# A change to a kernel

A Trainium2 kernel in raw Bass. Each change is traced through the code before it is run; then its result is given, and at the end why.

## The inputs

From the reference program:

~~~python
kernel_name = 'mk_adaln_d1_jaxref_r4_52f4b9'
_drawn_inputs = setup_inputs
def setup_inputs(seed: int=0):
    np.random.seed(seed)
    _w = jnp.asarray
    def _L0_attn_setup():
        import jax, jax.numpy as jnp
        import numpy as np
        EPS = 1e-15
        HEAD_DIM = 32
        PAD_VAL = 1.0
        key = jax.random.key(seed)
        k1, k2, k3, k4 = jax.random.split(key, 4)
        B, N, C = (2, 1024, 512)
        s = 1.0 / np.sqrt(C).astype(np.float32)
        x = jax.random.normal(k1, (B, N, C), jnp.float32)
        w_qkv = jax.random.normal(k2, (3 * C, C), jnp.float32) * s
        w_proj = jax.random.normal(k3, (C, C), jnp.float32) * s
        b_proj = jax.random.normal(k4, (C,), jnp.float32) * 0.01
        return {'x': x, 'w_qkv': w_qkv, 'w_proj': w_proj, 'b_proj': b_proj}
    _L0_attn_in = _L0_attn_setup()
    def _L0_ffn_setup():
        import jax, jax.numpy as jnp
        import numpy as np
        TOP_K = 2
        key = jax.random.key(seed)
        ks = jax.random.split(key, 4)
        G, S, F, E, H = (4, 512, 512, 8, 512)
        return {'x': jax.random.normal(ks[0], (G, S, F), dtype=jnp.float32), 'router_logits': jax.random.normal(ks[1], (F, E), dtype=jnp.float32) * 0.02, 'gating_einsum': jax.random.normal(ks[2], (E, 2, H, F), dtype=jnp.float32) * 0.02, 'linear': jax.random.normal(ks[3], (E, H, F), dtype=jnp.float32) * 0.02, 'per_expert_scale': jnp.ones((E,), dtype=jnp.float32), 'router_scale': jnp.ones((F,), dtype=jnp.float32)}
    _L0_ffn_in = _L0_ffn_setup()
    _L0_c = _w((lambda *s: np.random.randn(*s).astype(np.float32) * 0.05)(2, 512))
    _L0_wmod = _w((lambda *s: np.random.randn(*s).astype(np.float32) * 0.05)(512, 6 * 512) * 512 ** (-0.5))
    _d = {'L0_attn_x': _L0_attn_in['x'], 'L0_attn_w_qkv': _L0_attn_in['w_qkv'], 'L0_attn_w_proj': _L0_attn_in['w_proj'], 'L0_attn_b_proj': _L0_attn_in['b_proj'], 'L0_ffn_router_logits': _L0_ffn_in['router_logits'], 'L0_ffn_gating_einsum': _L0_ffn_in['gating_einsum'], 'L0_ffn_linear': _L0_ffn_in['linear'], 'L0_ffn_per_expert_scale': _L0_ffn_in['per_expert_scale'], 'L0_ffn_router_scale': _L0_ffn_in['router_scale'], 'L0_c': _L0_c, 'L0_wmod': _L0_wmod}
    _x0 = _d['L0_attn_x']
    _d['L0_attn_x'] = jax.random.normal(jax.random.fold_in(jax.random.key(seed), 1), (2, 4096, 512), dtype=_x0.dtype)
    del _x0
    return _d
def setup_inputs(seed=0):
    import zlib
    import numpy as np
    out = dict(_drawn_inputs(seed))
    spreads = {'L0_ffn_per_expert_scale': (1.0, 0.6), 'L0_ffn_router_scale': (1.0, 0.6)}
    factors = {'L0_attn_w_qkv': 8.0,
     'L0_attn_w_proj': 7.993,
     'L0_attn_b_proj': 8.0,
     'L0_ffn_router_logits': 6.807,
     'L0_ffn_gating_einsum': 5.853,
     'L0_ffn_linear': 5.858,
     'L0_c': 4.628,
     'L0_wmod': 4.646}
    for name, (base, spread) in spreads.items():
        noise = np.random.default_rng([zlib.crc32(name.encode()), seed]).standard_normal(out[name].shape)
        drawn = base * np.exp(spread * noise) if base else spread * noise
        out[name] = jnp.asarray(drawn.astype(out[name].dtype))
    for name, factor in factors.items():
        out[name] = (out[name] * factor).astype(out[name].dtype)
    return out
~~~

## The kernel

This version passes the check below. Parts that the changes do not touch are left out, as marked.

~~~python
from contextlib import ExitStack
import numpy as np
import concourse.bass as bass
from concourse import mybir
F32 = mybir.dt.float32
F32R = mybir.dt.float32r
BF16 = mybir.dt.bfloat16
I32 = mybir.dt.int32
U32 = mybir.dt.uint32
ALU = mybir.AluOpType
ACT = mybir.ActivationFunctionType
AX = mybir.AxisListType
P = 128
B, S, C = 2, 4096, 512
E, H = 8, 512
HEAD = 32
NT = B * S
FC = C // P
GT = 512
TPG = GT // P
NG = NT // GT
GPB = NG // B
HG = C // P
# ... lines 24 to 28 left out
EW = FC * 2 * H + (H // P) * C
DOWN = FC * 2 * H
QW = 1536
QPE = EW // QW
CAP = NT + P
ROW = 528
W_AT, TOK_AT = C, C + E
META = 12
ITEMS = (2 * NT + E * (P - 1)) // P
RING = 4
SCAT = 16 * 2 * TPG
PASSES = ((0, 0), (0, 1), (1, 0))
def at_least(eng, sem, value):
    if isinstance(value, int) and value <= 0:
        return
    eng.wait_ge(sem, value)
# ... lines 45 to 59 stand in the diff
    mod_d = nc.dram_tensor("mod_rows", (B, 6 * C), F32, kind="Internal").ap()
    xs = nc.dram_tensor("expert_rows", (E * CAP + P, ROW), F32, kind="Internal").ap()
    keep, ph1, ph2, ph3 = ExitStack(), ExitStack(), ExitStack(), ExitStack()
    def sb(stack, name, shape, dt, side=None):
        return stack.enter_context(nc.sbuf_tensor(name, shape, dt, side=side) if side else nc.sbuf_tensor(name, shape, dt))
    def sem(name):
        return keep.enter_context(nc.semaphore(name))
    bank = [keep.enter_context(nc.psum_tensor(f"bank{i}", [P, 512], F32)) for i in range(8)]
    ident = sb(keep, "ident", [P, P], F32)
    before = sb(keep, "before", [P, P], BF16)
# ... lines 70 to 72 left out
    iota_e = sb(keep, "iota_e", [P, E], F32)
    list_at = sb(keep, "list_at", [P, E], F32)
    lane = sb(keep, "lane", [P, 1], F32)
    item_no = sb(keep, "item_no", [P, ITEMS], F32)
    modcol = sb(keep, "modcol", [P, 2 * FC * B], F32)
    modbc = sb(keep, "modbc", [P, B, 4, C], F32)
    bproj = sb(keep, "bproj", [P, C], F32)
    gab = sb(keep, "gab", [P, B, C], F32)
    wproj_f = sb(keep, "wproj_f", [P, FC, C], F32)
    kv = sb(keep, "kv", [P, B, HG, VW], F32)
    rw = sb(keep, "rw", [P, FC, E], F32)
    rscale = sb(keep, "rscale", [P, FC], F32)
    pes_bc = sb(keep, "pes_bc", [P, E], F32)
# ... lines 86 to 91 stand in the diff
    xg = sb(ph1, "xg", [P, TPG, C], F32)
    hf = [sb(ph1, f"hf{i}", [P, FC, P], F32) for i in range(2)]
    h_t = [[sb(ph1, f"h_t{i}_{k}", [P, FC, GT], F32R) for k in ("hi", "lo")] for i in range(2)]
    k_sb = [sb(ph1, f"k_sb{i}", [P, C], F32) for i in range(2)]
# ... lines 96 to 107 left out
    ve = sb(ph1, "ve", [P, TPG], F32)
    lnv = sb(ph1, "lnv", [P, TPG], F32)
    y0 = sb(ph1, "y0", [P, TPG], F32)
    nt1 = sb(ph1, "nt1", [P, TPG], F32)
    nt2 = sb(ph1, "nt2", [P, TPG], F32)
# ... lines 113 to 126 left out
    x1 = sb(ph2, "x1", [P, TPG, C], F32)
    lnt = [sb(ph2, f"lnt{i}", [P, C], F32) for i in range(2)]
    rows = [sb(ph2, f"rows{i}", [P, TPG, ROW], F32) for i in range(2)]
    qb_spare = [rows[0][:, t, 0:C] for t in range(TPG)]
    h2t = sb(ph2, "h2t", [P, TPG, C], F32)
    sq_out = sb(ph2, "sq_out", [P, C], F32)
    lg_t = sb(ph2, "lg_t", [E, GT], F32)
    ss = sb(ph2, "ss", [P, TPG], F32)
    st2 = sb(ph2, "st2", [P, TPG, 6], F32)
# ... lines 136 to 152 stand in the diff
    ph2.close()
    wbuf = sb(ph3, "wbuf", [P, 2 * 2 * EW], F32R)
    xrow = [sb(ph3, f"xrow{i}", [P, ROW], F32) for i in range(RING)]
    x_t = [sb(ph3, f"x_t_{k}", [P, C], F32R) for k in ("hi", "lo")]
# ... lines 157 to 170 left out
    Y_B, H2_B, RB_B, D_B, R_B = bank[0:2], bank[2:4], bank[4:6], bank[6], bank[7]
# ... lines 172 to 177 left out
    s_passed = sem("waits_passed")
    s_id, s_vset, s_cexp, s_silu, s_modpe, s_modrow, s_colpe, s_col = (
        sem("ident_ready"), sem("vector_setup"), sem("c_exp_ready"), sem("silu_ready"), sem("mod_product"),
        sem("mod_row_ready"), sem("mod_col_turned"), sem("mod_col_ready"))
    s_gab = sem("gab_ready")
    s_hi, s_lo, s_elo = sem("split_hi"), sem("qkv_split_lo"), sem("expert_split_lo")
    s_var, s_seed, s_z, s_ln = sem("var_ready"), sem("rstd_seed"), sem("z_ready"), sem("ln1_step")
    s_T, s_hf, s_hhi, s_hlo = sem("z_turned"), sem("h_ready"), sem("h_hi_ready"), sem("h_lo_ready")
    s_q, s_qe = sem("q_done"), sem("q_taken")
    s_k, s_v, s_ke, s_ve, s_vk, s_kv = sem("k_done"), sem("v_done"), sem("k_taken"), sem("v_taken"), sem("kv_done"), sem("kv_added")
    s_aln = sem("scalar_ln_step")
    s_prep, s_kvm, s_kvt, s_kvte, s_mp, s_mf, s_mhi, s_mlo, s_sel = (
        sem("prep_step"), sem("sums_ready"), sem("sums_turned"), sem("turned_sums_taken"), sem("kvp_done"),
        sem("kvp_ready"), sem("kvp_hi_ready"), sem("kvp_lo_ready"), sem("sel_ready"))
    s_q2, s_x2, s_x1st, s_ksum = sem("q_back"), sem("x_back"), sem("x1_stored"), sem("ksum_ready")
    s_den, s_dene, s_aden, s_rec0, s_recstep, s_rec, s_rechi, s_reclo, s_rb, s_on = (
# ... lines 194 to 206 stand in the diff
    s_o, s_cur, s_gb0, s_gbr, s_or, s_add = sem("down_done"), sem("cur_ready"), sem("gb0_ready"), sem("gb_rows_step"), sem("out_rows_ready"), sem("rows_added")
    def wait_apart(eng, sem, value):
        at_least(eng, sem, value)
        if not isinstance(value, int):
            eng.sem_inc(s_passed, 1)
    def group_rows(t, g):
        return t[bass.ds(g * GT, GT), :].rearrange("(t p) c -> p t c", p=P)
    def has(g, ahead):
        return not isinstance(g, int) or g + ahead < NG
# ... lines 216 to 232 left out
    assert GPB == 8
    def phase1_over(eng):
        eng.wait_ge(s_kv, 2 * NG)
        eng.wait_ge(s_qst, 16 * NG)
        eng.wait_ge(s_wst, 32 * E * QPE)
# ... lines 238 to 248 stand in the diff
        sp.dma_start(c_sb[:, :], c_t).then_inc(s_c, 16)
        sp.dma_start(xg[:, :, :], group_rows(x, 0)).then_inc(s_x, 16)
        def load_wmod(m):
            if m in (2, 3):
# ... lines 253 to 282 left out
        def group1(g, par, last=False):
# ... lines 284 to 312 left out
        sp.wait_ge(s_padi, 1)
        sp.dma_start(out[NT:NT + P, :], padrow[:, 0:C]).then_inc(s_zst, 16)
        sp.wait_ge(s_padi, 2)
        sp.dma_start(xs[E * CAP:E * CAP + P, :], padrow[:, :]).then_inc(s_zst, 16)
        def group2(g, par):
# ... lines 318 to 321 left out
            sp.dma_start(group_rows(out, g), x1[:, :, :]).then_inc(s_x1st, 16)
            if more:
                load_x(g + 2, par)
        run_groups2(sp, group2)
# ... lines 326 to 335 stand in the diff
                sp.wait_ge(s_xt, i - RING + 1)
                wait_apart(sp, s_meta, i - RING + 1)
            r = sp.value_load(tables[0:1, 0, bass.ds(i, 1)], min_val=0, max_val=E * CAP)
            sp.dma_start(xrow[at][:, :], xs[bass.ds(r, P), :]).then_inc(s_xr[at], 16)
        def next_weights(i):
            e = sp.value_load(tables[0:1, 1, bass.ds(i, 1)], min_val=0, max_val=E - 1)
            e_after = sp.value_load(tables[0:1, 1, bass.ds(i + 1, 1)], min_val=0, max_val=E - 1)
            of_e = sp.value_load(tables[0:1, 2, bass.ds(i, 1)], min_val=0, max_val=ITEMS)
            def piece(q):
# ... lines 345 to 365 stand in the diff
            next_weights(i - RING)
        first = RING + 1
        with sp.Fori(0, (ITEMS - first) // RING) as j:
            for u in range(RING):
                step(first + RING * j + u, (first + u) % RING)
# ... lines 371 to 374 left out
        sp.wait_ge(s_add, 16 * ITEMS)
    @block.gpsimd
    def _(pool):
# ... lines 378 to 435 left out
        def low_on(g, par, j):
            pool.wait_ge(s_onhi, HG * g + j + 1)
            pool.tensor_tensor(on[par][1][:, j, :], onf[j % 2][:, :], f32(on[par][0][:, j, :]), ALU.subtract).then_inc(s_onlo, 1)
# ... lines 439 to 447 left out
        def number_rows(g, par):
            if not isinstance(g, int) or g:
                wait_apart(pool, s_rowm, 2 * g)
            pool.tensor_copy(rows[par][:, :, TOK_AT].bitcast(I32), tok_no[:, :]).then_inc(s_rowm, 1)
            wait_apart(pool, s_rowm, 2 * g + 1)
            pool.tensor_scalar(tok_no[:, :], tok_no[:, :], float(GT), None, ALU.add).then_inc(s_rowm, 1)
        def scatter(g, par):
            at_least(pool, s_scat, SCAT * g)
            pool.wait_ge(s_dest, g + 1)
            wait_apart(pool, s_rowm, 2 * g + 1)
            for t in range(TPG):
                for k in range(2):
# ... lines 460 to 471 stand in the diff
                low_on(g + 1, 1 - par, 3)
            if not isinstance(g, int) or g:
                scatter(g - 1, 1 - par)
            number_rows(g, par)
        add_bias(0, 0)
# ... lines 477 to 487 stand in the diff
            wait_apart(pool, s_add, 16 * i)
            pool.indirect_dma_start(out=out, out_offset=bass.IndirectOffsetOnAxis(cur_tok[:, 0:1], 0), in_=orow[:, :],
                                    in_offset=None, compute_op=ALU.add).then_inc(s_add, 16)
        item(0)
        with pool.Fori(1, ITEMS) as i:
            item(i)
        pool.wait_ge(s_add, 16 * ITEMS)
    @block.scalar
    def _(act):
# ... lines 497 to 499 left out
        def split_hi(turn, half, dst):
            act.wait_ge(s_raw[half], 16 * (turn + 1))
            act.activation(dst, raw[:, half, :], ACT.Copy).then_inc(s_hi, 1)
# ... lines 503 to 523 left out
        def group1(g, par, last=False):
# ... lines 525 to 565 left out
        def on_hi(g, par, j):
            act.wait_ge(s_on, HG * g + j + 1)
            at_least(act, s_y, TPG * (g - 1))
            act.activation(on[par][0][:, j, :], onf[j % 2][:, :], ACT.Copy).then_inc(s_onhi, 1)
# ... lines 570 to 577 left out
        def square(g, t, par):
            act.wait_ge(s_h2, TPG * g + t + 1)
            at_least(act, s_sq, TPG * g + t)
            if t == 0:
                at_least(act, s_var3, g)
            act.activation(sq_out[:, :], rows[par][:, t, 0:C], ACT.Square, accum_out=ss[:, t:t + 1]).then_inc(s_sq, 1)
        def h2t_copy(g, t):
            act.wait_ge(s_h2t, TPG * g + t + 1)
            act.activation(h2t[:, t, :], H2_B[t % 2][:, :], ACT.Copy).then_inc(s_h2te, 1)
# ... lines 587 to 590 left out
        def rms_seed(g):
# ... lines 592 to 595 left out
            act.activation(y3[:, :], ln3[:, :], ACT.Exp, scale=-0.5).then_inc(s_seed3, 1)
            aln3.end()
        def exps(g):
            act.wait_ge(s_dl, g + 1)
            act.activation(ex[:, :, :], dl[:, :, :], ACT.Exp).then_inc(s_ex, 1)
        def group2(g, par):
            before_it = not isinstance(g, int) or g > 0
            if before_it:
                rms_seed(g - 1)
# ... lines 605 to 625 stand in the diff
            square(g, 2, par)
            square(g, 3, par)
        for b in range(B):
# ... lines 629 to 673 left out
    def _(dve):
        tt, ts, stt = dve.tensor_tensor, dve.tensor_scalar, dve.scalar_tensor_tensor
        dve.memset(kv[:, :, :, :], 0.0).then_inc(s_kv, NG)
# ... lines 677 to 682 left out
        dve.wait_ge(s_cexp, 1)
        setup.did(ts(c_exp[:, :], c_exp[:, :], 1.0, None, ALU.add))
        setup.settle()
# ... lines 686 to 692 stand in the diff
            for t in range(TPG):
                lns.did(dve.bn_stats(st[:, t, :], xg[:, t, :]))
            lns.settle(wait_apart)
            for t in range(TPG):
                lns.did(dve.bn_aggr(mv[:, t, :], st[:, t, :]))
# ... lines 698 to 718 stand in the diff
            at_least(dve, s_hlo, TPG * g + t - 1)
            for f in range(FC):
                at = f * B + batch_of(g)
                last = ts(hf[t % 2][:, f, :], T_B[t % 2][:, f * P:(f + 1) * P], modcol[:, bass.ds(FC * B + at, 1)],
                          modcol[:, bass.ds(at, 1)], ALU.mult, ALU.add)
# ... lines 724 to 726 left out
            tt(h_t[par][1][:, :, t * P:(t + 1) * P], hf[t % 2][:, :, :], f32(h_t[par][0][:, :, t * P:(t + 1) * P]), ALU.subtract).then_inc(s_hlo, 1)
        def split_lo(turn, half, hi, lo):
            dve.wait_ge(s_hi, 2 * turn + half + 1)
            dve.wait_ge(s_raw[half], 16 * (turn + 1))
            tt(lo, raw[:, half, :], f32(hi), ALU.subtract).then_inc(s_lo, 1)
# ... lines 732 to 760 left out
        def group1(g, par, last=False):
# ... lines 762 to 789 left out
        mask = headmask[:, :].unsqueeze(1).to_broadcast([P, HG, P])
# ... lines 791 to 811 left out
        def rec_lo(g):
            dve.wait_ge(s_rechi, g + 1)
            tt(rec_hl[1][:, :], rec[:, :], f32(rec_hl[0][:, :]), ALU.subtract).then_inc(s_reclo, 1)
        def divide(g, par, j):
            dve.wait_ge(s_rb, HG * g + j + 1)
            at_least(dve, s_onlo, HG * g + j - 1)
            tt(onf[j % 2][:, :], RB_B[j % 2][:, :], qb[par][:, j, :], ALU.mult).then_inc(s_on, 1)
        ksum_of(0)
        for b in range(B):
            for a in range(HG):
                dve.wait_ge(s_mp, HG * b + a + 1)
                at_least(dve, s_mlo, HG * (b - 1) + a + 1)
                tt(qb_spare[a][:, :], M_B[a][:, :], modbc[:, b, 0, :], ALU.mult).then_inc(s_mf, 1)
            for a in range(HG):
                dve.wait_ge(s_mhi, HG * b + a + 1)
                tt(kvp[1][:, b, a, :], qb_spare[a][:, :], f32(kvp[0][:, b, a, :]), ALU.subtract).then_inc(s_mlo, 1)
# ... lines 828 to 974 stand in the diff
            its.did(ins)
            its.settle()
        dve.wait_ge(s_ranku, NG)
        dve.wait_ge(s_padi, 2)
        ts(pad_to[:, :], next_row[:, :], lane[:, 0:1], None, ALU.add).then_inc(s_padi, 1)
        step(tt(cnt[:, :], next_row[:, :], list_at[:, :], ALU.subtract))
        step(ts(cnti[:, :], cnt[:, :], 1.0, float(P - 1), ALU.max, ALU.add))
        step(ts(ntli[:, :], cnti[:, :], P.bit_length() - 1, None, ALU.arith_shift_right))
        step(dve.tensor_copy(ntl[:, :], ntli[:, :]))
# ... lines 984 to 1006 stand in the diff
            dve.wait_ge(s_xthi, i + 1)
            at_least(dve, s_u, i)
            tt(x_t[1][:, :], XT_B[:, :], f32(x_t[0][:, :]), ALU.subtract).then_inc(s_xtlo, 1)
        def keep_meta(i, at):
            dve.wait_ge(s_xr[at], 16 * ((i // RING if isinstance(i, int) else i >> 2) + 1))
            dve.tensor_copy(meta[at][:, :], xrow[at][:, W_AT:W_AT + META]).then_inc(s_meta, 1)
        def glu(i):
# ... lines 1014 to 1016 left out
            tt(hact[:, :], U_B[:, :], gact[:, :], ALU.mult).then_inc(s_h, 1)
        def act_lo(i):
            dve.wait_ge(s_hthi, i + 1)
            tt(act_t[1][:, :], HT_B[:, :], f32(act_t[0][:, :]), ALU.subtract).then_inc(s_htlo, 1)
# ... lines 1021 to 1054 left out
    def _(pe):
# ... lines 1056 to 1070 left out
        def turn(g, t):
# ... lines 1072 to 1094 left out
        def group1(g, par, last=False):
# ... lines 1096 to 1176 left out
        def turn_h2(g, par, t):
            pe.wait_ge(s_h2, TPG * g + t + 1)
            at_least(pe, s_h2te, TPG * g + t - 1)
            for f in range(FC):
                last = pe.transpose(H2_B[t % 2][:, f * P:(f + 1) * P], rows[par][:, t, f * P:(f + 1) * P], ident[:, :])
            last.then_inc(s_h2t, 1)
        def logits(g):
            pe.wait_ge(s_h2te, TPG * (g + 1))
            pe.wait_ge(s_dene, min(g + 3, NG) if isinstance(g, int) else g + 3)
            for f in range(FC):
                last = mm(D_B[0:E, :], rw[:, f, :], h2t[:, :, f * P:(f + 1) * P], start=(f == 0), stop=(f == FC - 1))
            last.then_inc(s_lgp, 1)
        def turn_logits(g):
            pe.wait_ge(s_lgt, g + 1)
            wait_apart(pe, s_ranku, g)
            for t in range(TPG):
                last = pe.transpose(R_B[:, t * E:(t + 1) * E], lg_t[:, t * P:(t + 1) * P], ident[0:E, 0:E])
            last.then_inc(s_lg, 1)
        def group2(g, par):
            before_it = not isinstance(g, int) or g > 0
            project(g, par, 0)
            if before_it:
# ... lines 1199 to 1218 stand in the diff
            if has(g, 2):
                denominators(g + 2, par)
        run_groups2(pe, group2)
        for t in range(TPG):
            turn_h2(NG - 1, 1, t)
# ... lines 1224 to 1229 left out
        def weights(e, at):
            base = pe.snap((e & 1) * (2 * EW), min_val=0, max_val=2 * EW)
            return lambda k, f: wbuf[:, bass.ds(base + (at(f) // QW * 2 * QW + k * QW + at(f) % QW), 512)]
        def turn_rows(i, at):
            pe.wait_ge(s_xr[at], 16 * ((i // RING if isinstance(i, int) else i >> 2) + 1))
# ... lines 1235 to 1302 left out
~~~

## The check

Each version is built for the chip and then run in the instruction-level simulator with its race detector on. The run must end, and the outputs must be finite and agree with the reference within bounds. A version can fail by a data race, a semaphore race, a deadlock, NaN or inf, wrong values, a read of memory that it has not written, or a refusal by the build. The simulator fills memory that was never written with NaN and refuses most reads of bytes that still belong to an earlier tile.

## Change 1, to the kernel above

~~~diff
--- before.py
+++ after.py
@@ -45,15 +45,18 @@
 class Steps:
     def __init__(self, eng, sem, each):
         self.eng, self.sem, self.each = eng, sem, each
-    def begin(self, turn):
-        self.base, self.n = turn * self.each, 0
-    def did(self, ins):
+    def begin(self, turn, missing=0):
+        self.base, self.n, self.at = turn * self.each - missing, 0, {}
+    def did(self, ins, name=None):
         self.n += 1
+        self.at[name] = self.n
         ins.then_inc(self.sem, 1)
+    def after(self, name, wait=at_least):
+        wait(self.eng, self.sem, self.base + self.at[name])
     def settle(self, wait=at_least):
         wait(self.eng, self.sem, self.base + self.n)
-    def end(self):
-        assert self.n == self.each, (self.n, self.each)
+    def end(self, missing=0):
+        assert self.n == self.each - missing, (self.n, self.each)
 def build(nc, x, c_t, wmod, wqkv, wproj, b_proj, r_w, r_scale, pes, moe_w, out):
     qd = nc.dram_tensor("q_rows", (NG * P, FC * GT), F32, kind="Internal").ap()
     wd = nc.dram_tensor("expert_split", (E * QPE * P, 2 * QW), F32, kind="Internal").ap()
@@ -86,6 +89,8 @@
     next_row = sb(keep, "next_row", [P, E], F32)
     tok_no = sb(keep, "tok_no", [P, TPG], F32)
     tables = sb(keep, "tables", [P, 3, ITEMS], I32)
+    padrow = sb(keep, "padrow", [P, ROW], F32)
+    pad_to = sb(keep, "pad_to", [P, E], U32)
     wq = [sb(ph1, f"wq_{k}", [P, 3 * FC * C], F32R) for k in ("hi", "lo")]
     raw = sb(ph1, "raw", [P, 2, QW], F32)
     sp_hl = [sb(ph1, f"split_{k}", [P, QW], F32R) for k in ("hi", "lo")]
@@ -136,17 +141,16 @@
     mv2 = sb(ph2, "mv2", [P, TPG, 2], F32)
     ve2, ln2, y2, na2, nb2, rstd2 = (sb(ph2, f"ln2_{i}", [P, TPG], F32) for i in range(6))
     ve3, ln3, y3, na3, nb3, rs3 = (sb(ph2, f"rms_{i}", [P, TPG], F32) for i in range(6))
-    lg, mx, oh0, oh1, mk, dl, ex, pr, ip, wts, pos = (sb(ph2, f"route_{i}", [P, TPG, E], F32) for i in range(11))
+    lg, mx, dl, ex, em, ip, wts, pos = (sb(ph2, f"route_{i}", [P, TPG, E], F32) for i in range(8))
+    oh = sb(ph2, "oh", [P, 2, TPG, E], F32)
     chosen = sb(ph2, "chosen", [P, 2, TPG, E], F32)
     destf = sb(ph2, "destf", [P, 2, TPG], F32)
     ix = sb(ph2, "ix", [P, TPG, E], U32)
-    ixf = sb(ph2, "ixf", [P, TPG, 2], F32)
+    ixf = sb(ph2, "ixf", [P, 2, TPG], F32)
     mkb = sb(ph2, "mkb", [P, TPG, E], BF16)
     se, rse, rn, rng, rrn = (sb(ph2, f"sum_{i}", [P, TPG], F32) for i in range(5))
     dest = [sb(ph2, f"dest{i}", [P, 2, TPG], U32) for i in range(2)]
-    padrow = sb(ph2, "padrow", [P, ROW], F32)
-    pad_to = sb(ph2, "pad_to", [P, E], U32)
-    cnt, ntl, cend, dlt = (sb(ph2, f"cnt_{i}", [P, E], F32) for i in range(4))
+    cnt, ntl, cend = (sb(ph2, f"cnt_{i}", [P, E], F32) for i in range(3))
     cnti = sb(ph2, "cnti", [P, E], I32)
     ntli = sb(ph2, "ntli", [P, E], I32)
     it_e, it_r, it_t, it_k = (sb(ph2, f"it_{i}", [P, ITEMS], F32) for i in range(4))
@@ -194,13 +198,13 @@
         sem("den_done"), sem("den_taken"), sem("scalar_den_step"), sem("recip_seed"), sem("recip_step"), sem("recip_ready"),
         sem("recip_hi_ready"), sem("recip_lo_ready"), sem("recip_spread"), sem("on_ready"))
     s_onhi, s_onlo, s_y, s_xb, s_x1 = sem("on_hi_ready"), sem("on_lo_ready"), sem("proj_done"), sem("xb_ready"), sem("x1_ready")
-    s_ln2, s_var2, s_seed2, s_aln2 = sem("ln2_step"), sem("var2_ready"), sem("rstd2_seed"), sem("scalar_ln2_step")
+    s_step2, s_var2, s_seed2, s_aln2 = sem("vector_step2"), sem("var2_ready"), sem("rstd2_seed"), sem("scalar_ln2_step")
     s_h2, s_sq, s_h2t, s_h2te = sem("h2_ready"), sem("sq_ready"), sem("h2_turned"), sem("h2t_ready")
     s_lgp, s_lgt, s_lg = sem("logits_done"), sem("logits_taken"), sem("logits_turned")
     s_var3, s_seed3, s_aln3, s_ex, s_dl = sem("rms_ready"), sem("rms_seed"), sem("scalar_rms_step"), sem("exp_ready"), sem("logits_less_max")
-    s_r1, s_r2, s_mk, s_rank, s_ranku = sem("route_step"), sem("place_step"), sem("mask_ready"), sem("rank_done"), sem("rank_taken")
+    s_mk, s_rank, s_ranku = sem("mask_ready"), sem("rank_done"), sem("rank_taken")
     s_rowm, s_free, s_dest, s_scat = sem("row_numbers"), sem("rows_free"), sem("dest_ready"), sem("rows_scattered")
-    s_it, s_pad, s_padi = sem("item_step"), sem("pads_scattered"), sem("pad_rows_ready")
+    s_it, s_pad0, s_pad, s_padi = sem("item_step"), sem("first_pads_scattered"), sem("pads_scattered"), sem("pad_rows_ready")
     s_w, s_xt, s_xthi, s_xtlo, s_meta = sem("weights_loaded"), sem("x_turned"), sem("x_hi_ready"), sem("x_lo_ready"), sem("meta_kept")
     s_xr = [sem(f"rows{i}_loaded") for i in range(RING)]
     s_g, s_u, s_ga, s_h, s_ht, s_hthi, s_htlo = sem("gate_done"), sem("up_done"), sem("gelu_ready"), sem("act_ready"), sem("act_turned"), sem("act_hi_ready"), sem("act_lo_ready")
@@ -238,11 +242,11 @@
         eng.wait_ge(s_gab, B)
     def phase2_over(eng):
         eng.wait_ge(s_scat, SCAT * NG)
-        eng.wait_ge(s_pad, 16 * E)
+        eng.wait_ge(s_pad0, 16)
         eng.wait_ge(s_x1st, 16 * NG)
         eng.wait_ge(s_zst, 32)
         eng.wait_ge(s_it, ITEM_STEPS)
-    ITEM_STEPS = 42 + 2 * (E - 1) + 2
+    ITEM_STEPS = 5 + E - 1 + 11
     block = keep.enter_context(nc.Block())
     @block.sync
     def _(sp):
@@ -326,10 +330,11 @@
         def load_piece(e, half, q):
             sp.dma_start(f32(wbuf[:, bass.ds(half * 2 * EW + q * 2 * QW, 2 * QW)]),
                          wd[bass.ds((e * QPE + q) * P, P), :]).then_inc(s_w, 16)
-        def load_weights(e, half):
-            for q in range(QPE):
-                load_piece(e, half, q)
-        load_weights(0, 0)
+        for q in range(QPE // 2):
+            load_piece(0, 0, q)
+        sp.wait_ge(s_scat, SCAT * (NG - 1))
+        for q in range(QPE // 2, QPE):
+            load_piece(0, 0, q)
         phase2_over(sp)
         def load_rows(i, at):
             if not isinstance(i, int) or i >= RING:
@@ -345,21 +350,26 @@
                 wait_apart(sp, s_w, 16 * QPE * (e + 1))
                 wait_apart(sp, s_o, i)
                 nxt = sp.value_load(tables[0:1, 1, bass.ds(i, 1)], min_val=0, max_val=E - 2) + 1
-                if q is None:
-                    q = sp.value_load(tables[0:1, 2, bass.ds(i, 1)], min_val=0, max_val=QPE - 1)
                 load_piece(nxt, nxt & 1, q)
             with sp.If(e > 0):
                 with sp.If(e < E - 1):
-                    with sp.If(of_e < QPE):
-                        piece(None)
-                    with sp.If(e_after > e):
-                        for q in range(1, QPE):
-                            with sp.If(of_e < q):
+                    with sp.If(of_e < 1):
+                        for q in range(QPE // 2):
+                            piece(q)
+                        with sp.If(e_after > e):
+                            for q in range(QPE // 2, QPE):
                                 piece(q)
-        for i in range(RING):
+                    with sp.If(of_e > 0):
+                        with sp.If(of_e < 2):
+                            for q in range(QPE // 2, QPE):
+                                piece(q)
+        load_rows(0, 0)
+        sp.wait_ge(s_pad, 16 * (E - 1))
+        for i in range(1, RING):
             load_rows(i, i)
         sp.wait_ge(s_w, 16 * QPE)
-        load_weights(1, 1)
+        for q in range(QPE):
+            load_piece(1, 1, q)
         load_rows(RING, 0)
         def step(i, at):
             load_rows(i, at)
@@ -460,12 +470,11 @@
                     pool.indirect_dma_start(out=xs, out_offset=bass.IndirectOffsetOnAxis(dest[par][:, k, t:t + 1], 0),
                                             in_=rows[par][:, t, :], in_offset=None).then_inc(s_scat, 16)
         def group2(g, par):
-            if has(g, 1):
-                low_on(g + 1, 1 - par, 0)
             if not isinstance(g, int) or g >= 2:
                 pool.wait_ge(s_scat, SCAT * (g - 1))
                 pool.sem_inc(s_free, 1)
             if has(g, 1):
+                low_on(g + 1, 1 - par, 0)
                 low_on(g + 1, 1 - par, 1)
                 add_bias(g + 1, 1 - par)
                 low_on(g + 1, 1 - par, 2)
@@ -477,11 +486,14 @@
         for j in range(HG):
             low_on(0, 0, j)
         run_groups2(pool, group2)
+        pool.wait_ge(s_padi, 3)
+        def pad(e):
+            return pool.indirect_dma_start(out=xs, out_offset=bass.IndirectOffsetOnAxis(pad_to[:, e:e + 1], 0),
+                                           in_=padrow[:, :], in_offset=None)
+        pad(0).then_inc(s_pad0, 16)
         scatter(NG - 1, 1)
-        pool.wait_ge(s_padi, 3)
-        for e in range(E):
-            pool.indirect_dma_start(out=xs, out_offset=bass.IndirectOffsetOnAxis(pad_to[:, e:e + 1], 0),
-                                    in_=padrow[:, :], in_offset=None).then_inc(s_pad, 16)
+        for e in range(1, E):
+            pad(e).then_inc(s_pad, 16)
         phase2_over(pool)
         def item(i):
             pool.wait_ge(s_or, i + 1)
@@ -605,21 +617,25 @@
             if has(g, 1):
                 rec_hi(g + 1)
             if before_it:
-                for t in range(TPG):
-                    h2t_copy(g - 1, t)
+                h2t_copy(g - 1, 0)
+                h2t_copy(g - 1, 1)
+            if has(g, 1):
+                on_hi(g + 1, 1 - par, 0)
             seed2(g, 0)
             if has(g, 1):
-                on_hi(g + 1, 1 - par, 0)
                 on_hi(g + 1, 1 - par, 1)
+            if before_it:
+                h2t_copy(g - 1, 2)
+                h2t_copy(g - 1, 3)
             square(g, 0, par)
+            square(g, 1, par)
             if before_it:
                 logits_out(g - 1)
-            square(g, 1, par)
-            if before_it:
-                exps(g - 1)
             if has(g, 1):
                 on_hi(g + 1, 1 - par, 2)
                 on_hi(g + 1, 1 - par, 3)
+            if before_it:
+                exps(g - 1)
             seed2(g, 1)
             if has(g, 2):
                 den_out(g + 2)
@@ -686,7 +702,7 @@
         setup.did(dve.reciprocal(c_exp[:, :], c_exp[:, :]))
         setup.settle()
         tt(silu_c[:, :], c_sb[:, :], c_exp[:, :], ALU.mult).then_inc(s_silu, 1)
-        lns = Steps(dve, s_ln, 2 * TPG + 4)
+        lns = Steps(dve, s_ln, 2 * TPG + 3)
         def stats1(g):
             lns.begin(g)
             dve.wait_ge(s_x, 16 * (g + 1))
@@ -698,21 +714,16 @@
             lns.settle()
             ts(ve[:, :], mv[:, :, 1], LN_EPS, None, ALU.add).then_inc(s_var, 1)
             dve.wait_ge(s_seed, g + 1)
-            newton(lns, y0[:, :], ve[:, :], nt1[:, :], nt2[:, :], None)
+            newton(lns, y0[:, :], ve[:, :], nt1[:, :], nt2[:, :])
             for t in range(TPG):
                 ts(xg[:, t, :], xg[:, t, :], mv[:, t, 0:1], nt2[:, t:t + 1], ALU.subtract, ALU.mult).then_inc(s_z, 1)
             lns.end()
-        def newton(steps, y, v, a, res, factor):
+        def newton(steps, y, v, a, res):
             steps.did(tt(a, y, y, ALU.mult))
             steps.settle()
-            steps.did(tt(a, a, v, ALU.mult))
+            steps.did(stt(a, a, -0.5, v, ALU.mult, ALU.mult))
             steps.settle()
-            steps.did(ts(a, a, -0.5, 1.5, ALU.mult, ALU.add))
-            steps.settle()
-            if factor is None:
-                steps.did(tt(res, y, a, ALU.mult))
-            else:
-                steps.did(stt(res, y, factor, a, ALU.mult, ALU.mult))
+            steps.did(stt(res, a, 1.5, y, ALU.add, ALU.mult))
             steps.settle()
         def turn1(g, t, par):
             dve.wait_ge(s_T, TPG * g + t + 1)
@@ -828,147 +839,266 @@
             if b == 0:
                 recip(0)
                 ksum_of(1)
-        l2 = Steps(dve, s_ln2, 2 * TPG + 2 * 4 + TPG)
+        NORM_STEPS, ROUTE_STEPS = 3 * TPG + 2 * 3, 20
+        turn = Steps(dve, s_step2, NORM_STEPS + ROUTE_STEPS)
+        def per_row(ap):
+            return ap.unsqueeze(2).to_broadcast([P, TPG, E])
+        def per_expert(ap):
+            return ap.unsqueeze(1).to_broadcast([P, TPG, E])
         def residual(g, t, par):
             dve.wait_ge(s_y, TPG * g + t + 1)
             dve.wait_ge(s_xb, TPG * g + t + 1)
             if t == 0:
                 at_least(dve, s_x1st, 16 * g)
             tt(x1[:, t, :], Y_B[t % 2][:, :], xb[par][:, t, :], ALU.add).then_inc(s_x1, 1)
+        def sums(g, t):
             dve.wait_ge(s_x1, TPG * g + t + 1)
-            l2.did(dve.bn_stats(st2[:, t, :], x1[:, t, :]))
-            l2.settle(wait_apart)
-            l2.did(dve.bn_aggr(mv2[:, t, :], st2[:, t, :]))
-        def var2(g, half):
-            h = slice(2 * half, 2 * half + 2)
-            l2.settle()
+            turn.did(dve.bn_stats(st2[:, t, :], x1[:, t, :]), f"sums{t}")
+        def moments(t):
+            turn.after(f"sums{t}", wait_apart)
+            turn.did(dve.bn_aggr(mv2[:, t, :], st2[:, t, :]), f"moments{t}")
+        def halves(half):
+            return slice(2 * half, 2 * half + 2)
+        def var2(half):
+            h = halves(half)
+            turn.after(f"moments{2 * half + 1}")
             ts(ve2[:, h], mv2[:, h, 1], LN_EPS, None, ALU.add).then_inc(s_var2, 1)
-        def rstd2_of(g, half):
-            h = slice(2 * half, 2 * half + 2)
+        def seed_squared(g, half):
+            h = halves(half)
             dve.wait_ge(s_seed2, 2 * g + half + 1)
-            newton(l2, y2[:, h], ve2[:, h], na2[:, h], rstd2[:, h], None)
-        def norm2(g, t, par):
-            dve.wait_ge(s_free, g + 1)
+            turn.did(tt(na2[:, h], y2[:, h], y2[:, h], ALU.mult), f"yy{half}")
+        def seed_error(half):
+            h = halves(half)
+            turn.after(f"yy{half}")
+            turn.did(stt(na2[:, h], na2[:, h], -0.5, ve2[:, h], ALU.mult, ALU.mult), f"vyy{half}")
+        def rstd2_of(half):
+            h = halves(half)
+            turn.after(f"vyy{half}")
+            turn.did(stt(rstd2[:, h], na2[:, h], 1.5, y2[:, h], ALU.add, ALU.mult), f"rstd{half}")
+        def mod_row_of(g, k):
             b = batch_of(g)
-            def bc(k):
-                return modbc[:, b, k, :] if isinstance(b, int) else modbc[:, bass.ds(b, 1), k, :].rearrange("p a n -> p (a n)")
+            return modbc[:, b, k, :] if isinstance(b, int) else modbc[:, bass.ds(b, 1), k, :].rearrange("p a n -> p (a n)")
+        def centred(g, t):
             at_least(dve, s_h2, TPG * g + t - 1)
-            l2.did(stt(lnt[t % 2][:, :], x1[:, t, :], mv2[:, t, 0:1], bc(2), ALU.subtract, ALU.mult))
-            l2.settle()
-            stt(rows[par][:, t, 0:C], lnt[t % 2][:, :], rstd2[:, t:t + 1], bc(1), ALU.mult, ALU.add).then_inc(s_h2, 1)
-        r1 = Steps(dve, s_r1, 4 + 1 + 2 * TPG + 4 + 10)
-        r2 = Steps(dve, s_r2, 4)
-        def per_row(ap):
-            return ap.unsqueeze(2).to_broadcast([P, TPG, E])
-        def per_expert(ap):
-            return ap.unsqueeze(1).to_broadcast([P, TPG, E])
+            if t % 2 == 0:
+                turn.after(f"moments{t + 1}")
+            turn.did(stt(lnt[t % 2][:, :], x1[:, t, :], mv2[:, t, 0:1], mod_row_of(g, 2), ALU.subtract, ALU.mult), f"centred{t}")
+        def normed(g, t, par):
+            if t == 0:
+                dve.wait_ge(s_free, g + 1)
+            turn.after(f"centred{t}")
+            if t % 2 == 0:
+                turn.after(f"rstd{t // 2}")
+            stt(rows[par][:, t, 0:C], lnt[t % 2][:, :], rstd2[:, t:t + 1], mod_row_of(g, 1), ALU.mult, ALU.add).then_inc(s_h2, 1)
         def rms_var(g):
-            r1.begin(g)
             dve.wait_ge(s_sq, TPG * (g + 1))
             ts(ve3[:, :], ss[:, :], 1.0 / C, RMS_EPS, ALU.mult, ALU.add).then_inc(s_var3, 1)
-        def choose(g):
+        def rms_seed_squared(g):
             dve.wait_ge(s_seed3, g + 1)
-            newton(r1, y3[:, :], ve3[:, :], na3[:, :], rs3[:, :], float(np.float32(C) ** np.float32(-0.5)))
+            turn.did(tt(na3[:, :], y3[:, :], y3[:, :], ALU.mult), "yy_rms")
+        def rms_seed_error():
+            turn.after("yy_rms")
+            turn.did(stt(na3[:, :], na3[:, :], -0.5, ve3[:, :], ALU.mult, ALU.mult), "vyy_rms")
+        def rms():
+            turn.after("vyy_rms")
+            turn.did(stt(rs3[:, :], na3[:, :], 1.5, y3[:, :], ALU.add, ALU.mult), "rms")
+        def logits(g):
             dve.wait_ge(s_lg, g + 1)
-            r1.did(tt(lg[:, :, :], R_B[:, 0:TPG * E].rearrange("p (t e) -> p t e", e=E), per_row(rs3[:, :]), ALU.mult))
-            r1.settle(wait_apart)
+            turn.after("rms")
+            turn.did(stt(lg[:, :, :], R_B[:, 0:TPG * E].rearrange("p (t e) -> p t e", e=E), float(np.float32(C) ** np.float32(-0.5)),
+                       per_row(rs3[:, :]), ALU.mult, ALU.mult), "logits")
+        def largest():
+            turn.after("logits", wait_apart)
             for t in range(TPG):
-                r1.did(dve.max(mx[:, t, :], lg[:, t, :]))
-            r1.settle()
+                last = dve.max(mx[:, t, :], lg[:, t, :])
+            turn.did(last, "largest")
+        def less_max():
+            turn.after("largest")
             tt(dl[:, :, :], lg[:, :, :], mx[:, :, 0:1].to_broadcast([P, TPG, E]), ALU.subtract).then_inc(s_dl, 1)
+        def where_largest():
             for t in range(TPG):
-                r1.did(dve.max_index(ix[:, t, :], mx[:, t, :], lg[:, t, :]))
-            r1.settle()
-            r1.did(dve.tensor_copy(ixf[:, :, :], ix[:, :, 0:2]))
-            r1.settle()
-            r1.did(tt(oh0[:, :, :], per_expert(iota_e[:, :]), ixf[:, :, 0:1].to_broadcast([P, TPG, E]), ALU.is_equal))
-            r1.did(tt(oh1[:, :, :], per_expert(iota_e[:, :]), ixf[:, :, 1:2].to_broadcast([P, TPG, E]), ALU.is_equal))
-            r1.settle()
-            tt(mkb[:, :, :], oh0[:, :, :], oh1[:, :, :], ALU.add).then_inc(s_mk, 1)
-            r1.did(tt(mk[:, :, :], oh0[:, :, :], oh1[:, :, :], ALU.add))
-        def weigh(g, par):
+                last = dve.max_index(ix[:, t, :], mx[:, t, :], lg[:, t, :])
+            turn.did(last, "where")
+        def chosen_two():
+            turn.after("where")
+            turn.did(dve.tensor_copy(ixf[:, :, :], ix[:, :, 0:2].rearrange("p t k -> p k t")), "two")
+        def one_hot():
+            turn.after("two")
+            turn.did(tt(oh[:, :, :, :], iota_e[:, :].unsqueeze(1).unsqueeze(1).to_broadcast([P, 2, TPG, E]),
+                      ixf[:, :, :].unsqueeze(3).to_broadcast([P, 2, TPG, E]), ALU.is_equal), "one_hot")
+        def mask():
+            turn.after("one_hot")
+            tt(mkb[:, :, :], oh[:, 0, :, :], oh[:, 1, :, :], ALU.add).then_inc(s_mk, 1)
+        def exp_sum(g):
             dve.wait_ge(s_ex, g + 1)
-            r1.did(dve.tensor_reduce(se[:, :], ex[:, :, :], AX.X, ALU.add))
-            r1.settle()
-            r1.did(dve.reciprocal(rse[:, :], se[:, :]))
-            r1.settle()
-            r1.did(tt(pr[:, :, :], ex[:, :, :], per_row(rse[:, :]), ALU.mult))
-            r1.settle()
-            r1.did(tt(ip[:, :, :], pr[:, :, :], mk[:, :, :], ALU.mult))
-            r1.settle()
-            r1.did(dve.tensor_reduce(rn[:, :], ip[:, :, :], AX.X, ALU.add))
-            r1.settle()
-            r1.did(ts(rng[:, :], rn[:, :], 0.0, None, ALU.is_le))
-            r1.settle()
-            r1.did(tt(rng[:, :], rng[:, :], rn[:, :], ALU.add))
-            r1.settle()
-            r1.did(dve.reciprocal(rrn[:, :], rng[:, :]))
-            r1.settle()
-            r1.did(tt(wts[:, :, :], ip[:, :, :], per_row(rrn[:, :]), ALU.mult))
-            r1.settle()
-            dve.wait_ge(s_free, g + 1)
-            r1.did(tt(rows[par][:, :, W_AT:W_AT + E], wts[:, :, :], per_expert(pes_bc[:, :]), ALU.mult))
-            r1.end()
-        def place(g, par):
-            r2.begin(g)
+            turn.did(dve.tensor_reduce(se[:, :], ex[:, :, :], AX.X, ALU.add), "exp_sum")
+        def exp_chosen(g):
+            dve.wait_ge(s_mk, g + 1)
+            turn.did(tt(em[:, :, :], ex[:, :, :], mkb[:, :, :], ALU.mult), "exp_chosen")
+        def exp_sum_recip():
+            turn.after("exp_sum")
+            turn.did(dve.reciprocal(rse[:, :], se[:, :]), "exp_sum_recip")
+        def probs():
+            turn.after("exp_sum_recip")
+            turn.did(tt(ip[:, :, :], em[:, :, :], per_row(rse[:, :]), ALU.mult), "probs")
+        def renorm():
+            turn.after("probs")
+            turn.did(dve.tensor_reduce(rn[:, :], ip[:, :, :], AX.X, ALU.add), "renorm")
+        def scaled():
+            turn.did(tt(wts[:, :, :], ip[:, :, :], per_expert(pes_bc[:, :]), ALU.mult), "scaled")
+        def renorm_guard():
+            turn.after("renorm")
+            turn.did(stt(rng[:, :], rn[:, :], 0.0, rn[:, :], ALU.is_le, ALU.add), "guarded")
+        def renorm_recip():
+            turn.after("guarded")
+            turn.did(dve.reciprocal(rrn[:, :], rng[:, :]), "renorm_recip")
+        def weights(par):
+            turn.after("renorm_recip")
+            turn.did(tt(rows[par][:, :, W_AT:W_AT + E], wts[:, :, :], per_row(rrn[:, :]), ALU.mult), "weights")
+        def places(g):
             dve.wait_ge(s_rank, g + 1)
-            r2.did(tt(pos[:, :, :], R_B[:, TPG * E:2 * TPG * E].rearrange("p (t e) -> p t e", e=E), per_expert(next_row[:, :]), ALU.add))
-            r2.settle()
+            turn.did(tt(pos[:, :, :], R_B[:, TPG * E:2 * TPG * E].rearrange("p (t e) -> p t e", e=E), per_expert(next_row[:, :]), ALU.add), "places")
+        def next_places():
+            turn.after("places")
             tt(next_row[:, :], next_row[:, :], R_B[:, 2 * TPG * E:2 * TPG * E + E], ALU.add).then_inc(s_ranku, 1)
-            r2.did(tt(chosen[:, 0, :, :], pos[:, :, :], oh0[:, :, :], ALU.mult))
-            r2.did(tt(chosen[:, 1, :, :], pos[:, :, :], oh1[:, :, :], ALU.mult))
-            r2.settle()
-            r2.did(dve.tensor_reduce(destf[:, :, :], chosen[:, :, :, :], AX.X, ALU.add))
-            dve.wait_ge(s_free, g + 1)
-            dve.wait_ge(s_r1, r1.each * (g + 1))
-            r2.settle()
+        def places_chosen():
+            turn.after("places")
+            turn.did(tt(chosen[:, :, :, :], pos[:, :, :].unsqueeze(1).to_broadcast([P, 2, TPG, E]), oh[:, :, :, :], ALU.mult), "chosen")
+        def two_places():
+            turn.after("chosen")
+            turn.did(dve.tensor_reduce(destf[:, :, :], chosen[:, :, :, :], AX.X, ALU.add), "two_places")
+        def destinations(par):
+            turn.after("two_places")
             dve.tensor_copy(dest[par][:, :, :], destf[:, :, :]).then_inc(s_dest, 1)
-            r2.end()
         def group2(g, par):
-            before_it = not isinstance(g, int) or g > 0
-            l2.begin(g)
-            if before_it:
+            router = not isinstance(g, int) or g > 0
+            last = not has(g, 1)
+            turn.begin(g, ROUTE_STEPS if router else 0)
+            if router:
                 rms_var(g - 1)
-            if has(g, 1):
+            if not last:
                 rec_lo(g + 1)
             if has(g, 2):
                 ksum_of(g + 2)
             residual(g, 0, par)
+            if router:
+                rms_seed_squared(g - 1)
+            sums(g, 0)
+            if router:
+                rms_seed_error()
             residual(g, 1, par)
-            var2(g, 0)
-            if has(g, 1):
+            moments(0)
+            sums(g, 1)
+            if router:
+                rms()
+            if not last:
                 divide(g + 1, 1 - par, 0)
+            moments(1)
+            if not last:
                 divide(g + 1, 1 - par, 1)
-            rstd2_of(g, 0)
-            norm2(g, 0, par)
-            norm2(g, 1, par)
+            var2(0)
+            centred(g, 0)
+            seed_squared(g, 0)
+            centred(g, 1)
+            seed_error(0)
             residual(g, 2, par)
-            if before_it:
-                choose(g - 1)
-            if has(g, 1):
+            rstd2_of(0)
+            sums(g, 2)
+            normed(g, 0, par)
+            moments(2)
+            normed(g, 1, par)
+            if router:
+                logits(g - 1)
+            if not last:
                 divide(g + 1, 1 - par, 2)
+            if router:
+                largest()
+            if not last:
                 divide(g + 1, 1 - par, 3)
+            if router:
+                less_max()
+                where_largest()
+                chosen_two()
+                one_hot()
+                mask()
             residual(g, 3, par)
-            var2(g, 1)
-            if before_it:
-                weigh(g - 1, 1 - par)
-            rstd2_of(g, 1)
-            if before_it:
-                place(g - 1, 1 - par)
-            norm2(g, 2, par)
-            norm2(g, 3, par)
+            if router and not last:
+                exp_sum(g - 1)
+            sums(g, 3)
+            if router and not last:
+                exp_sum_recip()
+                exp_chosen(g - 1)
+            moments(3)
+            if router and not last:
+                probs()
+            var2(1)
+            centred(g, 2)
+            if router:
+                places(g - 1)
+            seed_squared(g, 1)
+            if router and not last:
+                renorm()
+            centred(g, 3)
+            seed_error(1)
+            if router:
+                places_chosen()
+            if router and not last:
+                renorm_guard()
+                scaled()
+            rstd2_of(1)
+            if router:
+                two_places()
+            if router and not last:
+                renorm_recip()
+            normed(g, 2, par)
+            if router:
+                next_places()
+            if router and last:
+                exp_sum(g - 1)
+                exp_chosen(g - 1)
+            normed(g, 3, par)
+            if router and last:
+                finish_weights()
+            if router:
+                weights(1 - par)
+                destinations(1 - par)
             if has(g, 2):
                 recip(g + 2)
-            l2.end()
+            turn.end(0 if router else ROUTE_STEPS)
+        def finish_weights():
+            exp_sum_recip()
+            probs()
+            renorm()
+            scaled()
+            renorm_guard()
+            renorm_recip()
         rec_lo(0)
         for j in range(HG):
             divide(0, 0, j)
         recip(1)
         run_groups2(dve, group2)
+        turn.begin(NG, ROUTE_STEPS)
         rms_var(NG - 1)
-        choose(NG - 1)
-        weigh(NG - 1, 1)
-        place(NG - 1, 1)
+        rms_seed_squared(NG - 1)
+        rms_seed_error()
+        rms()
+        logits(NG - 1)
+        largest()
+        less_max()
+        where_largest()
+        chosen_two()
+        one_hot()
+        mask()
+        exp_sum(NG - 1)
+        exp_chosen(NG - 1)
+        finish_weights()
+        weights(1)
+        places(NG - 1)
+        next_places()
+        places_chosen()
+        two_places()
+        destinations(1)
+        turn.end(NORM_STEPS)
         its = Steps(dve, s_it, ITEM_STEPS)
         its.begin(0)
         def step(ins):
@@ -984,23 +1114,21 @@
         step(dve.tensor_copy(cend[:, :], ntl[:, :]))
         for e in range(1, E):
             step(tt(cend[:, e:e + 1], cend[:, e - 1:e], ntl[:, e:e + 1], ALU.add))
-        step(ts(dlt[:, :], ntl[:, :], -float(P), float(CAP), ALU.mult, ALU.add))
-        step(ts(it_r[:, :], item_no[:, :], float(P), None, ALU.mult))
-        step(ts(it_e[:, :], item_no[:, :], 0.0, None, ALU.mult))
-        step(dve.tensor_copy(it_k[:, :], item_no[:, :]))
-        for e in range(E - 1):
-            step(stt(it_e[:, :], item_no[:, :], cend[:, e:e + 1], it_e[:, :], ALU.is_ge, ALU.add))
-            step(ts(it_t[:, :], item_no[:, :], cend[:, e:e + 1], dlt[:, e:e + 1], ALU.is_ge, ALU.mult))
-            step(tt(it_r[:, :], it_r[:, :], it_t[:, :], ALU.add))
-            step(ts(it_t[:, :], item_no[:, :], cend[:, e:e + 1], ntl[:, e:e + 1], ALU.is_ge, ALU.mult))
-            step(tt(it_k[:, :], it_k[:, :], it_t[:, :], ALU.subtract))
-        step(ts(it_t[:, :], item_no[:, :], cend[:, E - 1:E], None, ALU.is_lt))
-        step(ts(it_r[:, :], it_r[:, :], -float(E * CAP), None, ALU.add))
-        step(tt(it_r[:, :], it_r[:, :], it_t[:, :], ALU.mult))
-        step(ts(it_r[:, :], it_r[:, :], float(E * CAP), None, ALU.add))
-        step(dve.tensor_copy(tables[:, 0, :], it_r[:, :]))
-        step(dve.tensor_copy(tables[:, 1, :], it_e[:, :]))
-        step(dve.tensor_copy(tables[:, 2, :], it_k[:, :]))
+        lies = [h2t[:, 0:2, :].rearrange("p a n -> p (a n)")[:, 0:ITEMS * (E - 1)].rearrange("p (i e) -> p i e", e=E - 1),
+                h2t[:, 2:4, :].rearrange("p a n -> p (a n)")[:, 0:ITEMS * (E - 1)].rearrange("p (i e) -> p i e", e=E - 1)]
+        def all_experts(ap):
+            return ap[:, 0:E - 1].unsqueeze(1).to_broadcast([P, ITEMS, E - 1])
+        step(tt(lies[0], item_no[:, :].unsqueeze(2).to_broadcast([P, ITEMS, E - 1]), all_experts(cend[:, :]), ALU.is_ge))
+        its.did(dve.tensor_reduce(it_e[:, :], lies[0], AX.X, ALU.add))
+        step(tt(lies[1], lies[0], all_experts(ntl[:, :]), ALU.mult))
+        step(dve.tensor_reduce(it_t[:, :], lies[1], AX.X, ALU.add))
+        step(tt(it_k[:, :], item_no[:, :], it_t[:, :], ALU.subtract))
+        step(ts(it_r[:, :], it_e[:, :], float(CAP), -float(E * CAP), ALU.mult, ALU.add))
+        step(stt(it_r[:, :], it_k[:, :], float(P), it_r[:, :], ALU.mult, ALU.add))
+        step(stt(it_r[:, :], item_no[:, :], cend[:, E - 1:E], it_r[:, :], ALU.is_lt, ALU.mult))
+        step(ts(tables[:, 0, :], it_r[:, :], float(E * CAP), None, ALU.add))
+        its.did(dve.tensor_copy(tables[:, 1, :], it_e[:, :]))
+        its.did(dve.tensor_copy(tables[:, 2, :], it_k[:, :]))
         its.end()
         phase2_over(dve)
         def x_lo(i):
@@ -1199,20 +1327,20 @@
                 turn_h2(g - 1, 1 - par, 0)
                 turn_h2(g - 1, 1 - par, 1)
             project(g, par, 1)
-            if before_it:
-                turn_h2(g - 1, 1 - par, 2)
-                turn_h2(g - 1, 1 - par, 3)
             if has(g, 1):
                 spread(g + 1, 0)
                 spread(g + 1, 1)
             if before_it:
-                logits(g - 1)
+                turn_h2(g - 1, 1 - par, 2)
+                turn_h2(g - 1, 1 - par, 3)
             project(g, par, 2)
             if before_it:
-                turn_logits(g - 1)
+                logits(g - 1)
             if has(g, 1):
                 spread(g + 1, 2)
                 spread(g + 1, 3)
+            if before_it:
+                turn_logits(g - 1)
             project(g, par, 3)
             if before_it:
                 rank(g - 1)
~~~

### Trace

**Step 1. Hunks in order.**
- `Steps`: names (`at`, `after`) and `missing`.
- `padrow`, `pad_to` move from ph2 to keep. `oh0`, `oh1`, `mk`, `pr`, `dlt` go; `oh`, `em` come; `ixf` becomes `[P,2,TPG]`.
- Semaphores: `s_step2` replaces `s_ln2`, `s_r1`, `s_r2`; `s_pad0` is added.
- `phase2_over` waits on `s_pad0`; `ITEM_STEPS` changes.
- SP: first weights load in two parts, next-weights pieces are regrouped, and row loads start before the other pads are done.
- Pool: `low_on` moves after the free wait; pad 0 moves before the last scatter.
- ACT: group order. DVE: shorter Newton, interleaved router, new item tables in `h2t`. PE: group order.

**Step 2. Do the counts agree?**
`NORM_STEPS` = 3*4+6 = 18: four each of sums, moments and centred, plus yy, vyy and rstd twice. Router: yy_rms, vyy_rms, rms, logits, largest, where, two, one_hot (8), exp_sum, exp_chosen, exp_sum_recip, probs, renorm, scaled, guarded, renorm_recip, weights (17), places, chosen, two_places (20). Group 0 has base 0 and 18 steps. Group 1 has base 38-20 = 18. Group 8 has base 304-20 = 284. The tail has base 16*38-20 = 588 with 20 steps, and `turn.end(NORM_STEPS)` asks 38-18 = 20. `ITEM_STEPS` = 5+7+11 = 23, matching 4 count steps, one copy, 7 adds and 11 table steps. All agree.

**Step 3. Newton and new arithmetic.**
`stt(a, a, -0.5, v, mult, mult)` then `stt(res, a, 1.5, y, add, mult)` gives y(1.5-0.5vy²), the same value as before. The factor C^-0.5 moved into `logits`, which takes one PSUM input, `R_B`, and one SBUF input, within the PSUM page's limit. `renorm_guard` computes (rn<=0)+rn. Weights are ip*pes/rn, as before up to rounding. `one_hot` and `chosen` use three free dims.

**Step 4. Item tables.**
ITEMS = (16384+1016)//128 = 135, and 135*7 = 945 fits in 1024. Is `h2t` still being read? `turn_logits` waits on logits that came from the PE reading `h2t`, and the DVE has passed `s_lg` NG, so that read is over. it_k = item - tiles of finished experts; it_r = e*CAP + 128*k - E*CAP, times is_lt, plus E*CAP. The item is in expert e's list, or the dump row when past the end. Only the last writers use `did` without a settle, and `phase2_over` waits on `s_it`.

**Step 5. Group order across engines: is there a cycle?**
PE: project 0, turn_h2 0,1, project 1, spread 0,1, turn_h2 2,3, project 2, logits, spread 2,3, turn_logits, project 3, rank. DVE does divide 0,1 before it waits on `s_lg`, so spread 2,3 can find their banks. `turn_logits` needs `logits_out`, which ACT places after square 0,1; those need normed 0,1, which the DVE issues before `logits`. on_hi 2,3 need divide 2,3, which follow `logits`. `exps` needs `less_max`, after divide 3. `residual(g,3)` needs project 3, behind `turn_logits`. `rank` needs `mask`, issued before `residual(g,3)`. Pool's free wait needs scatter g-2, whose `s_dest` came in the group before. No cycle appears on printed lines.

**Step 6. The norm chain in a middle group.**
`moments(t)` waits on sums{t}. `var2(half)` waits on the odd moment, which is counted after the even one. `seed_squared` waits on ACT's seed. `seed_error`, `rstd2_of` and `normed` each wait on their producer. `lnt[t%2]` is reused after `s_h2` reaches TPG*g+t-1, so normed t-2 is done. Covered.

**Step 7. The router chain in the steady order: does every read have its wait?**
The group issues, when `router and not last`: `exp_sum(g - 1)`, `sums(g, 3)`, `exp_sum_recip()`, `exp_chosen(g - 1)`, `moments(3)`, `probs()`. In group 1 (base 18), counting turn steps: sums0, yy, vyy, moments0, sums1, rms, moments1 are 1 to 7 in some order; then centred0, yy0, centred1, vyy0, rstd0, sums2, moments2 (14), logits 15, largest 16, where 17, two 18, one_hot 19, exp_sum 20, sums3 21, exp_sum_recip 22, exp_chosen 23, moments3 24, probs 25.

`exp_chosen` writes em: `tt(em, ex, mkb, mult)`, step 23. `probs` reads it: `turn.after("exp_sum_recip")` waits for 18+22 = 40, then `tt(ip, em, per_row(rse), mult)`. The write of em makes the count 41. So the wait passes before em is signalled.

Does another wait between them cover it? `moments(3)` waits on "sums3", 18+21 = 39, below 41, and the `sem_inc` on `s_passed` that its wait adds in the looped groups is a sequencer step, not a completion. `exp_chosen`'s own wait on `s_mk`, and the wait on `s_ex` in `exp_sum`, come before it. `probs` has no other wait. Nothing orders the write of em before its read but queue order.

The Trainium skill's VectorE page says the drain does not make a same-engine read-after-write safe and wants a semaphore. It also says one intervening op removed the staleness as measured; bn_aggr stands between, so the chip may read right values, but that is no ordering a race detector can rest on.

**Step 8. Does it hold in the other orders?**
In the last group and the tail, `exp_chosen` comes before `finish_weights`, whose first call is `exp_sum_recip`. Its count is then higher than exp_chosen's, so `probs` is covered. The fault lies only in groups 1 to NG-2, which are most of them. From group 2 on, a stale em would be the prior group's; in group 1 unwritten.

**Step 9. The rest of the router.**
`renorm` waits on probs. `scaled` comes after `renorm` in both orders. `weights` waits on renorm_recip, which is after scaled. `destinations` waits on two_places, earlier than weights; `s_dest` is raised by a later instruction on the strict-FIFO VectorE, so Pool's read of the weights hangs on completion in queue order, a weaker suspicion than step 7. `normed(g,0)` has already waited on `s_free` for these rows. `next_places` waits on places.

**Step 10. Pads and weights.**
Pad 0 needs `s_padi` 3, which needs `s_ranku` NG, independent of the last scatter. Its rows lie past list 0, apart from scattered rows. `load_rows(0,0)` reads list 0, after `s_pad0` and all scatters; the others wait on `s_pad` 16*7. `padrow` is in keep, so late pads read live memory. SP's wait of SCAT*(NG-1) is sound, because `scatter(NG-1)` waits for that same value before it issues. Pieces: of_e 0 loads 0,1, and 2,3 also if e ends; of_e 1 loads 2,3. Each is loaded once. Which ph2 bytes pieces 2,3 cover depends on lines left out.

**Step 11. Weighing.**
Counts, arithmetic, order across engines and pads close. The em read in `probs` does not: its wait is one step too low in every steady group, on every schedule. It is met in group 1. The forecast is a data race reported on em.

Verdict before the run: it fails with a data race (chance of passing: 13 in 100).

### Result

The version failed with a data race.

~~~text
RaceCondition: Single-core race (core 0)
READ(route_4) without proper synchronization with prior op WRITE(route_4) which is DVE instruction #808, but this READ is only synchronized with DVE instructions through #807.
Prior Instruction I-5738 : DVE TensorTensor wait:S[mask_ready]>=1 out=[dt.float32@route_4_set:[[32, 128], [1, 32]]] in=[dt.float32@route_3_set:[[32, 128], [1, 32]], dt.bfloat16@mkb_set:[[32, 128], [1, 32]]] op=AluOpType.mult  update:S[vector_step2]++1
Current Instruction I-5742 : DVE TensorTensor wait:S[vector_step2]>=40 out=[dt.float32@route_5_set:[[32, 128], [1, 32]]] in=[dt.float32@route_4_set:[[32, 128], [1, 32]], dt.float32@sum_1_set:[[4, 128], [1, 4], [0, 8]]] op=AluOpType.mult  update:S[vector_step2]++1
~~~

## Trying a fix

Step 7 found this fault: `route_4` is `em`, I-5738 is `exp_chosen` (#808, count 41), and I-5742 is `probs`, whose wait for 40 reaches only `exp_sum_recip` (#807). Issuing `exp_chosen` first, as the other orders do, makes that existing wait cover both producers.

~~~diff
--- before.py
+++ after.py
@@ -1027,6 +1027,6 @@
             sums(g, 3)
             if router and not last:
+                exp_chosen(g - 1)
                 exp_sum_recip()
-                exp_chosen(g - 1)
             moments(3)
             if router and not last:
~~~

In group 1 `exp_chosen` becomes count 40 and `exp_sum_recip` 41, so the wait in `probs` counts both. The waits on `s_ex`, `s_mk` and `exp_sum` stay before their readers, and the number of steps is unchanged. No other router read lacks its producer's count. The remaining risk lies in what the first fault hid: the early weight pieces over bytes of ph2, the tables in `h2t`, and the late pads. Chance of passing: 83 in 100.

The patched version passed the check.

The pass confirms that the wait in `probs` covers both producers; the patched version was not run on a chip. The swap cures the fault and adds no wait. It gives up only the issue of `exp_sum_recip` ahead of `exp_chosen` in the steady groups. Adding `turn.after("exp_chosen")` inside `probs` would serve as well, and would not depend on the callers' order.

## Why change 1 failed

A wait for a count orders a read only behind the instructions up to that count, and queue order on VectorE does not stand in for it. The message shows this, and the Trainium skill's VectorE page agrees: the drain does not make a same-engine read-after-write safe. Before the change, the `r1.settle()` calls in `weigh` waited for all of the router's counts so far before each dependent read, in whatever order the producers were issued. On a chip harm is unclear: only `dve.bn_aggr` stands between.

The trace in hindsight. Step 7 decided it, with group 1 as the first group whose router runs. Step 8 rightly clears the last group and the tail.

Recounted: 18 and 20 steps, bases 18, 284 and 588, 23 item steps, 135 items and 945 values all hold.

Two side remarks are false, and neither touches the verdict. Step 4 says that only the last writers use `did` without a settle, but the reduce into `it_e` does too; the settle of the `step` after it covers that write before `it_e` is read. Step 9 puts two_places earlier than weights, which holds in the groups but not in the tail, where `weights(1)` is issued before `two_places()`.

Step 9 leaves a doubt about `destinations`, whose wait on two_places does not cover the weights in the groups. Those lines are unchanged in the patched version, which passed, so the checker accepts them there; the chip is not settled by that. Steps 5 and 10 rested partly on left-out lines. The patched version keeps those orders and the early weight pieces, and its run met neither a deadlock nor a clash of memory.

To carry over. When VectorE steps are interleaved and waits go to named counts, check for each instruction that every input's producer, and every earlier reader or writer of what it overwrites, is counted no later than a step that this instruction or an earlier one on the engine has waited for, or is covered by a wait on another semaphore or an explicit drain. Do this separately in each order in which the calls are issued.
